# A change to a kernel

A Trainium2 kernel in raw Bass. Each change is traced through the code before it is run; then its result is given, and at the end why.

## The inputs

From the reference program:

~~~python
kernel_name = 'mk_gnn_ffn_d1_gnn_r16_0338d9'
~~~

The reference program's inputs, by name, type and shape:

~~~text
x: float32 [625, 768]
src: int32 [20000]
dst: int32 [20000]
L0_gnn_W1: float32 [768, 1024]
L0_gnn_a_src1: float32 [4, 256]
L0_gnn_a_dst1: float32 [4, 256]
L0_gnn_b1: float32 [1024]
L0_gnn_g1: float32 [1024]
L0_gnn_be1: float32 [1024]
L0_gnn_Wr1: float32 [768, 1024]
L0_gnn_br1: float32 [1024]
L0_gnn_W2: float32 [1024, 768]
L0_gnn_a_src2: float32 [1, 768]
L0_gnn_a_dst2: float32 [1, 768]
L0_gnn_b2: float32 [768]
L0_gnn_g2: float32 [768]
L0_gnn_be2: float32 [768]
L0_gnn_Wr2: float32 [1024, 768]
L0_gnn_br2: float32 [768]
L0_ffn_ln1_g: float32 [768]
L0_ffn_ln1_b: float32 [768]
L0_ffn_ln2_g: float32 [768]
L0_ffn_ln2_b: float32 [768]
L0_ffn_Wq: float32 [12, 768, 64]
L0_ffn_Wk: float32 [12, 768, 64]
L0_ffn_Wv: float32 [12, 768, 64]
L0_ffn_Wp: float32 [768, 768]
L0_ffn_bp: float32 [768]
L0_ffn_Wg: float32 [768, 8]
L0_ffn_W1: float32 [8, 768, 3072]
L0_ffn_b1: float32 [8, 3072]
L0_ffn_W2: float32 [8, 3072, 768]
L0_ffn_b2: float32 [8, 768]
~~~

## The kernel

This version passes the check below. Parts that the changes do not touch are left out, as marked.

~~~python
from contextlib import ExitStack
import concourse.bass as bass
from concourse import mybir
F32, F16, I32, U32 = mybir.dt.float32, mybir.dt.float16, mybir.dt.int32, mybir.dt.uint32
ACT = mybir.ActivationFunctionType
ALU = mybir.AluOpType
AX_X = mybir.AxisListType.X
BIG = 1e30
BANK = 512
SLOT = 2 * BANK
SLOTS = 4
def item_plan(T, HEADS, FH, FC):
    plan = [(("edges",), "D"), (("bounds",), "D")]
    plan += [(("x0T", t), "AD"[t % 2]) for t in range(T)]
    for t in range(T):
        plan += [(("xl1", t), "A"), (("count", t), "D")]
    for layer, heads in ((1, HEADS), (2, 1)):
        if layer == 2:
            for t in range(T + 1):
                if t < T:
                    plan.append((("h1T", t), "D"))
                if t >= 1:
# ... lines 23 to 60 left out
def gnn_moe_kernel(nc, x, src, dst, g_W1, g_as1, g_ad1, g_b1, g_g1, g_be1, g_Wr1, g_br1, g_W2, g_as2, g_ad2,
                   g_b2, g_g2, g_be2, g_Wr2, g_br2, ln1_g, ln1_b, ln2_g, ln2_b, Wq, Wk, Wv, Wp, bp, Wg,
                   W1, b1, W2, b2, out):
    N, D = x.shape
    NE = src.shape[0]
    P = 125
    T = N // P
    HEADS, HID = g_as1.shape
    HC = HEADS * HID
    FH, _, HS = Wq.shape
    E, _, DF = W1.shape
    KD, KH = D // 128, HC // 128
    FC = FH * HS // 128
    G, J = 40, NE // (40 * P)
    assert T * P == N and G * J * P == NE and FC * 128 == FH * HS and HS == 64
    SCALE = float(D) ** -0.5
    EPS = 1e-5
    PP, NP = P + 1, N + 1
    C, CW = 6, DF // 6
    CK = CW // 128
    assert CW == BANK and C % 2 == 0
    BR = 128
    NB = T + E - 1
# ... lines 84 to 89 left out
    hs_dram = nc.dram_tensor("sorted_tokens", [(NB + 2) * BR, D], F32, kind="Internal").ap()
    ts_dram = nc.dram_tensor("sorted_totals", [(NB + 2) * BR, D], F32, kind="Internal").ap()
    is_dram = nc.dram_tensor("sorted_ids", [(NB + 2) * BR, 1], I32, kind="Internal").ap()
    NOWHERE = 1 << 20
    with ExitStack() as ctx:
        def sem(name):
            return ctx.enter_context(nc.semaphore(name))
        SW = 6144
        area = ctx.enter_context(nc.sbuf_tensor("area", [128, 6 * SW], F32))
        TW, XW, CWD = KH * (N + 1), T * D, T * N
        low = ctx.enter_context(nc.sbuf_tensor("low", [128, TW + 2 * XW + CWD], F32))
        psum = ctx.enter_context(nc.psum_tensor("psum", [128, SLOTS * SLOT], F32))
        def A(slot, at, n, parts=128):
            return area[0:parts, slot * SW + at:slot * SW + at + n]
        def v3(ap, a):
            return ap.rearrange("p (a b) -> p a b", a=a)
        T_ = low[:, 0:TW]
        X_ = low[0:P, TW:TW + XW]
        S_ = low[0:P, TW + XW:TW + 2 * XW]
        C_ = low[0:P, TW + 2 * XW:TW + 2 * XW + CWD]
# ... lines 110 to 117 left out
        def parts(slot, n):
            return [A(slot, q * n // 2, n // 2).bitcast(F16) for q in range(2)]
        SCALE_UP = 64.0
# ... lines 121 to 123 left out
        AHEAD_G = 4
# ... lines 125 to 146 left out
        QW, KW = T * PP // 2, FC * NP // 2
# ... lines 148 to 150 left out
        QT = [[v3(q_places[2 * h + part].bitcast(F16), T) for part in range(2)] for h in range(FH)]
        KT = [v3(A(3, part * KW, KW).bitcast(F16), FC) for part in range(2)]
        Vt = [v3(A(2, part * T * D // 2, T * D // 2, P).bitcast(F16), T) for part in range(2)]
        O = v3(A(0, 0, T * D, P), T)
# ... lines 155 to 158 left out
        ROWS = 5
# ... lines 160 to 169 left out
        RING = 6
        raw = [low[:, at + q * W1W:at + (q + 1) * W1W] for at in (TW, TW + 2 * XW, TW + XW) for q in range(2)]
        assert W1W == W2W and 2 * W1W + D <= XW and 2 * W1W <= CWD
        y_o = low[:, TW + 2 * W1W:TW + 2 * W1W + D]
        xt = T_[:, 0:D]
        turned = v3(xt, KD)
        at_t = [D]
        def carve(n):
            at_t[0] += n
            assert at_t[0] <= 4400
            return T_[:, at_t[0] - n:at_t[0]]
# ... lines 181 to 184 left out
        UNITS = [(w, c, q) for s in range(1, C + 2) for w, c in ((1, s - 1), (2, s - 2)) if 0 <= c < C
                 for q in range(2)]
        U = len(UNITS)
        unit_of = {key: u for u, key in enumerate(UNITS)}
        assert U % RING == 0
        def unit_parts(u):
            w, c, q = UNITS[u]
            n = (KD if w == 1 else CK) // 2
            return [part[:, q * n:(q + 1) * n, :] for part in (w1_s if w == 1 else w2_s)[c]]
        def raw_view(u):
            return v3(raw[u % RING], (KD if UNITS[u][0] == 1 else CK) // 2)
        smalls = ctx.enter_context(nc.sbuf_tensor("smalls", [128, 528], F32))
        carved = [0]
        def small(parts, *shape, dt=F32):
            n = 1
            for k in shape:
                n *= k
            v = smalls[0:parts, carved[0]:carved[0] + n]
            carved[0] += n
            assert carved[0] <= 528
            if dt is not F32:
                v = v.bitcast(dt)
            return v3(v, shape[0]) if len(shape) == 2 else v
# ... lines 208 to 217 left out
        ids = small(128, 1, dt=U32)
        tab = small(1, 4, NB, dt=I32)
        nblocks = small(1, 1, dt=I32)
        at3 = 4096 + 2 * N + 4 * J * G
        g_i, mm_s, v_b = A(3, at3, 2, G), A(3, at3 + 2, 2, G), A(3, at3 + 4, 2 * T, G)
        first_node, touches = A(3, at3 + 14, T, G), A(3, at3 + 19, T, G)
        vm, rr, ri = A(3, at3 + 24, 1, 2 * T), A(3, at3 + 25, 2 * T, 1), A(3, at3 + 35, 2 * T, 1).bitcast(I32)
        nowhere = A(3, at3 + 45, NB + 2).bitcast(I32)
        assert at3 + 45 + NB + 2 <= SW
        at2 = [5120]
        def scratch(parts, *shape):
            n = shape[0] * (shape[1] if len(shape) == 2 else 1)
            v = A(2, at2[0], n, parts)
            at2[0] += n
            assert at2[0] <= SW
            return v3(v, shape[0]) if len(shape) == 2 else v
# ... lines 234 to 236 left out
        nblk, nblk_sum, start, active, active_sum, order, base8, junk8 = (scratch(P, E) for _ in range(8))
        block_no, match, prod, tab_f = scratch(1, NB), scratch(1, NB, E), scratch(1, NB, E), scratch(1, 4, NB)
        before = A(3, 2 * KW + N + D, PP // 2, P).bitcast(F16)[:, 0:P]
        ones16 = scratch(P, PP // 2).bitcast(F16)[:, 0:P]
# ... lines 241 to 250 left out
        act_emptied, dve_emptied = sem("act_emptied"), sem("dve_emptied")
# ... lines 252 to 264 left out
        summed = sem("summed")
# ... lines 266 to 277 left out
        turned_ok = sem("turned_ok")
        xt_in, xt_used, xtT, ht_ok = sem("xt_in"), sem("xt_used"), sem("xtT"), sem("ht_ok")
        hid_mm, hid_cp, hid_tr, hid_relu, hid_used = (sem(n) for n in ("hid_mm", "hid_cp", "hid_tr", "hid_relu", "hid_used"))
        hidhi_ok = sem("hidhi_ok")
        y_cp, y_out, rest_in = sem("y_cp"), sem("y_out"), sem("rest_in")
        tokens_drained, go = sem("tokens_drained"), sem("go")
        ids_scattered, totals_scattered = sem("ids_scattered"), sem("totals_scattered")
        sel_ok = sem("sel_ok")
        def place(name, n=SLOT, parts=128):
            s = item[name] % SLOTS
            return psum[0:parts, s * SLOT:s * SLOT + n]
        def free(pe, name):
            if item[name] >= SLOTS:
                who, n = emptied[item[name] - SLOTS]
                pe.wait_ge(act_emptied if who == "A" else dve_emptied, n)
        def done(eng, name):
            eng.wait_ge(made, item[name] + 1)
        def was_emptied(eng, name):
            who, n = emptied[item[name]]
            eng.wait_ge(act_emptied if who == "A" else dve_emptied, n)
        def tview(name, k, n, parts=128):
            return v3(place(name, k * 128, parts), k)[:, :, 0:n]
        def bcast(row, parts):
            return bass.AP(tensor=row.tensor, offset=row.offset, ap=[[0, parts], [1, row.shape[0]]])
        def spread(ap, shape, keep):
            steps = [[0, shape[1]], [0, shape[2]]]
            steps[keep - 1] = [1, shape[keep]]
            return bass.AP(tensor=ap.tensor, offset=ap.offset, ap=[[ap.ap[0][0], shape[0]], *steps])
        PARTS = ((0, 0), (0, 1), (1, 0))
        POOL_UNITS = [u for u in range(U) if u % 3 == 2]
        def wait_split(eng, a, u, back_=0):
            mine = POOL_UNITS if u in POOL_UNITS else [k for k in range(U) if k not in POOL_UNITS]
            eng.wait_ge(pool_low_ok if u in POOL_UNITS else dve_low_ok,
                        a * len(mine) + (1 + back_) * len(mine) + mine.index(u) + 1)
        def wait_chunk(eng, a, w, c):
            wait_split(eng, a, unit_of[w, c, 1])
            if (unit_of[w, c, 1] in POOL_UNITS) != (unit_of[w, c, 0] in POOL_UNITS):
                wait_split(eng, a, unit_of[w, c, 0])
        HALVES = (slice(0, 64), slice(64, 128))
        AHEAD, PER_STEP = 3, U // (C + 2)
        assert U % (C + 2) == 0
        def slice_(convert, a, b, k):
            for u in range(k * PER_STEP, (k + 1) * PER_STEP):
                convert(a, b, u)
        def expert_blocks(eng, convert, first_tokens, block_steps, block_end):
            blocks = eng.value_load(nblocks[0:1, 0:1], min_val=1, max_val=NB)
            first_tokens(0)
            for k in range(AHEAD):
                slice_(convert, 0, 0, k)
            with eng.Fori(0, blocks) as b:
                e = eng.value_load(tab[0:1, 0, bass.ds(b, 1)], min_val=0, max_val=E - 1)
                a = eng.value_load(tab[0:1, 1, bass.ds(b, 1)], min_val=0, max_val=E - 1)
                is_first = eng.value_load(tab[0:1, 2, bass.ds(b, 1)], min_val=0, max_val=1)
                new_next = eng.value_load(tab[0:1, 3, bass.ds(b, 1)], min_val=0, max_val=1)
                SPLIT = C + 2 - AHEAD
                with eng.If(is_first > 0):
                    for s_ in range(SPLIT):
                        block_steps(b, e, s_)
                        slice_(convert, a, b, s_ + AHEAD)
                with eng.Else():
                    for s_ in range(SPLIT):
                        block_steps(b, e, s_)
                with eng.If(new_next > 0):
                    for s_ in range(SPLIT, C + 2):
                        block_steps(b, e, s_)
                        slice_(convert, a + 1, b + 1, s_ - SPLIT)
                with eng.Else():
                    for s_ in range(SPLIT, C + 2):
                        block_steps(b, e, s_)
                block_end(b)
        block = ctx.enter_context(nc.Block())
        @block.sync
        def _(sp):
            sp.dma_start(edge_i[:, 0, :], src.rearrange("(g n) -> g n", g=G)).then_inc(edges_in, 16)
            sp.dma_start(edge_i[:, 1, :], dst.rearrange("(g n) -> g n", g=G)).then_inc(edges_in, 16)
            for t in range(T):
                sp.dma_start(tok[:, t, :], x[t * P:(t + 1) * P, :]).then_inc(x_in, 16)
            sp.dma_start(w1_g, g_W1.rearrange("(k p) n -> p k n", p=128)).then_inc(w1g_in, 16)
            sp.dma_start(wr1_g, g_Wr1.rearrange("(k p) n -> p k n", p=128)).then_inc(wr1g_in, 16)
            for r, a in zip(row_a, (g_as1, g_ad1)):
                sp.dma_start(r, bcast(a.rearrange("h c -> (h c)"), P)).then_inc(arows1_in, 16)
            for n, a in (("br1", g_br1), ("b1", g_b1), ("g1", g_g1), ("be1", g_be1)):
                sp.dma_start(row1[n], bcast(a, P)).then_inc(rows1_in, 16)
            for i, a in enumerate((ln1_g, ln1_b, ln2_g, ln2_b)):
                sp.dma_start(cols[:, i, :], a.rearrange("(k p) -> p k", p=128),
                             allow_slow_non_contiguous=True).then_inc(small_in, 16)
            sp.dma_start(wg_s[:, :, :], Wg.rearrange("(k p) e -> p k e", p=128)).then_inc(small_in, 16)
            done(sp, ("count", T - 1))
            sp.dma_start(v3(staged, KH), g_W2.rearrange("(k p) n -> p k n", p=128)).then_inc(w2g_in, 16)
            sp.wait_ge(g_low, 1)
            sp.dma_start(v3(staged, KH), g_Wr2.rearrange("(k p) n -> p k n", p=128)).then_inc(wr2g_in, 16)
            sp.wait_ge(epi_c, T)
            for n, a in (("br2", g_br2), ("b2", g_b2), ("g2", g_g2), ("be2", g_be2)):
                sp.dma_start(row2[n], bcast(a, P)).then_inc(rows2_in, 16)
            for r, a in zip(row_a2, (g_as2, g_ad2)):
                sp.dma_start(r, bcast(a.rearrange("h c -> (h c)"), P)).then_inc(arows2_in, 16)
            def load_heads(whole, W, signal):
                for k in range(KD):
                    sp.dma_start(v3(whole, KD)[:, k, :].rearrange("p (h s) -> p h s", h=FH),
                                 W[:, k * 128:(k + 1) * 128, :].rearrange("h p s -> p h s")).then_inc(signal, 16)
# ... lines 378 to 393 left out
            sp.wait_ge(routed, 1)
            blocks = sp.value_load(nblocks[0:1, 0:1], min_val=1, max_val=NB)
            sp.wait_ge(summed, T)
            with sp.Fori(0, blocks) as b:
                e = sp.value_load(tab[0:1, 0, bass.ds(b, 1)], min_val=0, max_val=E - 1)
                a = sp.value_load(tab[0:1, 1, bass.ds(b, 1)], min_val=0, max_val=E - 1)
                is_first = sp.value_load(tab[0:1, 2, bass.ds(b, 1)], min_val=0, max_val=1)
                with sp.If(is_first > 0):
                    for u, (w, c, q) in enumerate(UNITS):
# ... lines 403 to 408 left out
                        if w == 1:
                            half_chunk = W1[bass.ds(e, 1), q * D // 2:(q + 1) * D // 2, c * CW:(c + 1) * CW]
                        else:
                            half_chunk = W2[bass.ds(e, 1), c * CW + q * CW // 2:c * CW + (q + 1) * CW // 2, :]
                        sp.dma_start(raw_view(u), half_chunk.rearrange("a (k p) n -> p (a k) n", p=128))\
                            .then_inc(raw_in[u % RING], 16)
        @block.gpsimd
        def _(pool):
            n = [0]
            def link(ins):
                n[0] += 1
                ins.then_inc(pstep, 1)
                pool.wait_ge(pstep, n[0])
# ... lines 422 to 436 left out
            zeros = zero16.bitcast(F32)
            zsrc = bass.AP(tensor=zeros.tensor, offset=zeros.offset, ap=[[zeros.ap[0][0], 128], [0, NB + 2], [1, 256]])
            for rows in (hs_dram, ts_dram):
                for c in range(0, D, 256):
                    pool.dma_start(rows.rearrange("(q p) n -> p q n", p=BR)[:, :, c:c + 256],
                                   zsrc).then_inc(padded, 16)
            link(pool.iota(token_id, pattern=[[P, T]], base=0, channel_multiplier=1))
            link(pool.memset(ids, NOWHERE))
            link(pool.memset(nowhere, NOWHERE))
            pool.dma_start(is_dram.rearrange("(p q) n -> p (q n)", p=BR), nowhere).then_inc(padded, 16)
            norms = [0]
            def inverse_root(t0, t1):
                norms[0] += 1
                pool.wait_ge(var_ok, norms[0])
                link(pool.tensor_scalar(rstd[:, t0:t1], mv[:, t0:t1, 1], EPS, None, ALU.add))
                pool.tensor_tensor(rstd[:, t0:t1], rstd[:, t0:t1], half[:, t0:t1], ALU.pow).then_inc(rstd_ok, 1)
            inverse_root(0, T)
            def split(loaded, n, whole, high_low):
                pool.wait_ge(loaded, n)
                link(pool.tensor_scalar(whole, whole, SCALE_UP, None, ALU.mult))
                link(pool.tensor_copy(high_low[0], whole))
                pool.tensor_tensor(high_low[1], whole, high_low[0], ALU.subtract).then_inc(weights_split, 1)
# ... lines 459 to 488 left out
            link(pool.memset(zero8, 0.0))
            link(pool.iota(block_no, pattern=[[1, NB]], base=0, channel_multiplier=0, allow_small_or_imprecise_dtypes=True))
            link(pool.iota(iota8, pattern=[[1, E]], base=0, channel_multiplier=0, allow_small_or_imprecise_dtypes=True))
            pool.iota(desc8, pattern=[[-1, E]], base=E, channel_multiplier=0,
                      allow_small_or_imprecise_dtypes=True).then_inc(consts, 1)
            for q in range(2):
                rows = slice(q * KD * D // 2, (q + 1) * KD * D // 2)
                split(wp_in, 32, wp_staged[q], [part[:, rows] for part in wp_parts])
            done(pool, ("OT", 0))
            pool.memset(A(2, 0, T * 64 + D), 0.0).then_inc(zeroed, 1)
            for t in range(T):
                inverse_root(t, t + 1)
            pool.wait_ge(padded, 32 * (D // 256) + 16)
            pool.wait_ge(ln_done["n2"], T)
            pool.wait_ge(routed, 1)
            for t in range(T):
                pool.indirect_dma_start(hs_dram, bass.IndirectOffsetOnAxis(ap=pos_i[:, t:t + 1], axis=0),
                                        n2[:, t, :], None).then_inc(scattered, 16)
            for t in range(T):
                pool.indirect_dma_start(is_dram, bass.IndirectOffsetOnAxis(ap=pos_i[:, t:t + 1], axis=0),
                                        token_id[:, t:t + 1], None).then_inc(ids_scattered, 16)
            was_emptied(pool, ("b2sum", T - 1))
            for t in range(T):
                pool.indirect_dma_start(ts_dram, bass.IndirectOffsetOnAxis(ap=pos_i[:, t:t + 1], axis=0),
                                        total[:, t, :], None).then_inc(totals_scattered, 16)
            pool.wait_ge(scattered, 16 * T)
            pool.wait_ge(summed, T)
            link(pool.memset(y_o, 0.0))
            def low_unit(a, u):
                high_, low_ = unit_parts(u)
                pool.wait_ge(high_ok, a * U + (u + 1))
                pool.tensor_tensor(low_, raw_view(u), high_, ALU.subtract).then_inc(pool_low_ok, 1)
            def send_rows():
                pool.indirect_dma_start(out, bass.IndirectOffsetOnAxis(ap=ids, axis=0), y_o, None,
                                        bounds_check=N - 1, oob_is_err=False).then_inc(y_out, 16)
            pool.sem_inc(pool_low_ok, len(POOL_UNITS))
            blocks = pool.value_load(nblocks[0:1, 0:1], min_val=1, max_val=NB)
            with pool.Fori(0, blocks) as b:
                a = pool.value_load(tab[0:1, 1, bass.ds(b, 1)], min_val=0, max_val=E - 1)
                is_first = pool.value_load(tab[0:1, 2, bass.ds(b, 1)], min_val=0, max_val=1)
                early = AHEAD * PER_STEP
                with pool.If(is_first > 0):
                    for u in POOL_UNITS:
                        if u < early:
                            low_unit(a, u)
                pool.wait_ge(y_cp, b + 1)
                pool.sem_inc(go, 1)
                send_rows()
                with pool.If(is_first > 0):
                    for u in POOL_UNITS:
                        if u >= early:
                            low_unit(a, u)
            blocks = pool.value_load(nblocks[0:1, 0:1], min_val=1, max_val=NB)
            pool.wait_ge(y_cp, blocks + 1)
            pool.sem_inc(go, 1)
            send_rows()
            pool.wait_ge(y_out, blocks * 16 + 16)
            pool.sem_inc(go, 1)
        @block.scalar
        def _(act):
            last = [-1]
            def emptied_by(name, ins):
                assert plan[item[name]][1] == "A" and item[name] > last[0]
                last[0] = item[name]
                ins.then_inc(act_emptied, 1)
            def copy(name, dst, src):
                done(act, name)
                emptied_by(name, act.activation(dst, src, ACT.Copy))
# ... lines 557 to 560 left out
            def no_edge(d):
                act.wait_ge(counted, d + 1)
                act.activation(absent[:, d, :], counts[:, d, :], ACT.Relu, scale=-BIG, bias=big).then_inc(absent_ok, 1)
            for d in range(T):
                lo = act.value_load(ri[0:1, 2 * d + 1:2 * d + 2], min_val=0, max_val=G - 1)
                groups = act.value_load(ri[0:1, 2 * d:2 * d + 1], min_val=1, max_val=G)
                if d:
                    done(act, ("count", d - 1))
                act.sem_inc(distance_ok[d], 1)
                act.sem_inc(src_act_ready[d], 1)
                with act.Fori(0, groups) as i:
                    act.wait_ge(src_act_ready[d], i + 1)
                    act.activation(distance[:, 0:N], iota16[:, 0:N], ACT.Abs, scale=-1.0,
                                   bias=eT[:, 0, J - 1, bass.ds(lo + i, 1)]).then_inc(distance_ok[d], 1)
                    act.wait_ge(distance_ok[d], i + 2)
                    act.sem_inc(act_turn, 1)
                    act.wait_ge(oh_used[d], i + 1)
                    act.activation(oh_src[:, bass.ds(i % AHEAD_G * (J * NP) + (J - 1) * NP, N)], distance[:, 0:N],
                                   ACT.Relu, scale=-1.0, bias=ones[0:P, 0:1]).then_inc(src_act_ready[d], 1)
                copy(("xl1", d), xl1[:, d, :], place(("xl1", d), HC, P))
# ... lines 581 to 583 left out
            def xl2_copy(t):
                done(act, ("xl2", t))
                emptied_by(("xl2", t), act.activation(xl2[:, t, :], place(("xl2", t), D, P), ACT.Copy, scale=1.0 / SCALE_UP))
            def graph_high(loaded, high_low):
                act.wait_ge(loaded, 16)
                act.activation(high_low[0], staged, ACT.Copy, scale=SCALE_UP).then_inc(g_high, 1)
            for layer, heads in ((1, HEADS), (2, 1)):
# ... lines 591 to 602 left out
                for i in range(n + 2):
                    g = before_ + i
                    def probT_copy():
                        if i >= 4:
                            done(act, ("agg", layer, i - 4))
                        copy(("probT", layer, i - 2), probT[i % 2], tview(("probT", layer, i - 2), T, P, P))
                    def source_row(h):
                        copy(("src_row", layer, h), src_row[h % 2], place(("src_row", layer, h), N, P))
                    if i < n:
# ... lines 612 to 614 left out
                        if t == 0:
                            was_emptied(act, ("src_row", layer, h))
                        if i >= 4:
                            done(act, ("probT", layer, i - 4))
# ... lines 619 to 628 left out
            def V_high(t):
                done(act, ("V", t))
                act.activation(Vt[0][:, t, :], place(("V", t), D, P), ACT.Copy, scale=1.0 / SCALE_UP).then_inc(part_high, 1)
            def weights_high(loaded, whole, high_low):
                act.wait_ge(loaded, 16 * KD)
                act.activation(high_low[0], whole, ACT.Copy, scale=SCALE_UP).then_inc(w_high, 1)
# ... lines 635 to 637 left out
            for t in range(T):
# ... lines 639 to 647 left out
                emptied_by(("hT", t), ins)
                was_emptied(act, ("hT", t))
                act.activation(hT[0][:, :, t * P:(t + 1) * P], raw_, ACT.Copy).then_inc(hT_high, 1)
                if t >= 1:
# ... lines 652 to 666 left out
            for i in range(n + 3):
# ... lines 668 to 674 left out
                if i < n:
                    was_emptied(act, ("score", i))
                    if i >= 4:
                        was_emptied(act, ("pv", i - 4))
                    w = (i // FH + 1) * P
                    act.activation(abuf[i % ROWS][:, 0:w], abuf[i % ROWS][:, 0:w], ACT.Exp, scale=-1.0,
# ... lines 681 to 697 left out
            act.wait_ge(routed, 1)
            act.sem_inc(hid_cp, 2)
            def high_part(a, b, u):
                w, c, q = UNITS[u]
                if c == C - 1:
                    act.wait_ge(scattered, 16 * T)
                if c == 2:
                    done(act, ("b2sum", T - 1))
                act.wait_ge(raw_in[u % RING], a * (U // RING * 16) + (u // RING + 1) * 16)
                act.wait_ge(hid_mm if w == 1 else hid_used, b * C + (c + 1))
                act.activation(unit_parts(u)[0], raw_view(u), ACT.Copy).then_inc(high_ok, 1)
            def tokens_high(b):
                act.wait_ge(turned_ok, b + 1)
                act.wait_ge(hid_mm, b * C + C)
                act.activation(ht[0], turned, ACT.Copy).then_inc(hthi_ok, 1)
            def block_steps(b, e, s_):
                if s_ < C:
                    act.wait_ge(hid_mm, b * C + (C + s_ + 1))
                    act.wait_ge(hid_tr, b * C + (s_ + 1))
                    act.activation(hid[s_ % 2], psum[:, (s_ % 2) * BANK:(s_ % 2 + 1) * BANK],
                                   ACT.Copy).then_inc(hid_cp, 1)
                if s_ == 4:
                    act.wait_ge(ids_scattered, 16 * T)
                    act.wait_ge(totals_scattered, 16 * T)
                    act.wait_ge(y_out, b * 16 + 16)
                    act.dma_start(y_o, ts_dram[bass.ds(b * BR, BR), :]).then_inc(rest_in, 16)
                    act.dma_start(ids, is_dram.bitcast(U32)[bass.ds(b * BR, BR), :]).then_inc(rest_in, 16)
                if s_ == C:
                    tokens_high(b + 1)
                if 1 <= s_ <= C:
                    c = s_ - 1
                    act.wait_ge(relu_ok, b * C + (c + 1))
                    act.wait_ge(hid_used, b * C + (C + c - 1))
                    act.activation(hidT[c % 2][0], v3(relu, CK), ACT.Copy).then_inc(hidhi_ok, 1)
            def block_end(b):
                act.wait_ge(ht_ok, b + 2)
                act.dma_start(xt, hs_dram[bass.ds(b * BR + 2 * BR, BR), :]).then_inc(xt_in, 16)
            act.wait_ge(scattered, 16 * T)
            act.dma_start(xt, hs_dram[0:BR, :]).then_inc(xt_in, 16)
            def first_tokens(b):
                tokens_high(b)
                act.wait_ge(ht_ok, b + 1)
                act.dma_start(xt, hs_dram[BR:2 * BR, :]).then_inc(xt_in, 16)
            expert_blocks(act, high_part, first_tokens, block_steps, block_end)
            blocks = act.value_load(nblocks[0:1, 0:1], min_val=1, max_val=NB)
            act.wait_ge(xt_in, blocks * 16 + 32)
            act.sem_inc(tokens_drained, 1)
        @block.vector
        def _(dve):
            n = [0]
            def link(ins):
                n[0] += 1
                ins.then_inc(step, 1)
                dve.wait_ge(step, n[0])
            last = [-1]
            def emptied_by(name, ins):
                assert plan[item[name]][1] == "D" and item[name] > last[0]
                last[0] = item[name]
                ins.then_inc(dve_emptied, 1)
            norms = [0]
            def variance(view, width, t0=0, t1=T):
                for t in range(t0, t1):
                    for q in range(2):
                        ins = dve.bn_stats(stats[:, t, 6 * q:6 * q + 6], view[:, t, q * width // 2:(q + 1) * width // 2])
                link(ins)
                for t in range(t0, t1):
                    ins = dve.bn_aggr(mv[:, t, :], stats[:, t, :])
                ins.then_inc(var_ok, 1)
                norms[0] += 1
                dve.wait_ge(rstd_ok, norms[0])
            def normal(out_, in_, t):
                return dve.tensor_scalar(out_, in_, mv[:, t, 0:1], rstd[:, t:t + 1], ALU.subtract, ALU.mult)
# ... lines 770 to 778 left out
            for q in range(2):
                link(dve.tensor_scalar(v3(v_b, T)[:, :, q], touches, g_i[:, q:q + 1], None, ALU.mult))
            dve.sem_inc(bounds_v, 1)
            done(dve, ("edges",))
            dve.tensor_reduce(vm, place(("edges",))[0:2 * T, BANK:BANK + G], AX_X, ALU.max).then_inc(bounds_v, 1)
            emptied_by(("edges",), dve.tensor_copy(
                eT[:, :, :, 0:G], place(("edges",), 2 * J * G, P).rearrange("p (a j g) -> p a j g", a=2, j=J)))
            done(dve, ("bounds",))
            emptied_by(("bounds",), dve.tensor_copy(rr, place(("bounds",), 2 * T, 1)))
            was_emptied(dve, ("bounds",))
            rv = rr.rearrange("p (d a) -> p a d", a=2)
            link(dve.tensor_scalar(rv[:, 1, :], rv[:, 1, :], -1.0, float(G), ALU.mult, ALU.add))
# ... lines 791 to 803 left out
            def attention_values(layer, t, heads, width, xl, rows):
                was_emptied(dve, (f"xl{layer}", t))
                for h in range(heads):
                    for q, (row, a, sign) in enumerate(zip(rows, (a_src, a_dst), (1.0, -1.0))):
                        junk = TW + (2 * h + q) * width
                        ins = dve.tensor_tensor_reduce(low[0:P, junk:junk + width], xl[:, t, h * width:(h + 1) * width],
                                                       row[:, h * width:(h + 1) * width], sign, 0.0, ALU.mult,
                                                       ALU.add, a[:, t, h:h + 1])
                link(ins)
            for d in range(T):
                lo = dve.value_load(ri[0:1, 2 * d + 1:2 * d + 2], min_val=0, max_val=G - 1)
                groups = dve.value_load(ri[0:1, 2 * d:2 * d + 1], min_val=1, max_val=G)
                columns = iota16[:, P * d:P * d + P]
                columns = bass.AP(tensor=columns.tensor, offset=columns.offset, ap=[columns.ap[0], [0, J], [1, P]])
                with dve.Fori(0, groups) as i:
                    dve.wait_ge(oh_used[d], i + 1)
                    dve.sem_inc(dve_turn, 1)
                    dve.tensor_tensor(v3(oh_dst[:, bass.ds(i % AHEAD_G * (J * 128), J * 128)], J)[:, :, 0:P], columns,
                                      eT[:, 1, :, bass.ds(lo + i, 1)].broadcast_to([P, J, P]), ALU.is_equal)
                    for j in range(J - 1):
                        ins = dve.tensor_scalar(oh_src[:, bass.ds(i % AHEAD_G * (J * NP) + j * NP, N)], iota16[:, 0:N],
                                                eT[:, 0, j, bass.ds(lo + i, 1)], None, ALU.is_equal)
                    ins.then_inc(oh_ready[d], 1)
                attention_values(1, d, HEADS, HID, xl1, row_a)
                done(dve, ("count", d))
                emptied_by(("count", d), dve.tensor_copy(counts[:, d, :], place(("count", d), N, P)))
                was_emptied(dve, ("count", d))
                diag = counts[:, d, P * d:P * d + P]
                dve.tensor_tensor(diag, diag, ident[0:P, 0:P], ALU.add).then_inc(counted, 1)
            diag_src = low[0:P, TW + XW + CWD:TW + XW + CWD + N]
            def source_diagonals(layer, h):
                if (layer, h) != (1, 0):
                    done(dve, ("src_row", *((layer, h - 1) if h else (1, HEADS - 1))))
                for t in range(T):
                    ins = dve.tensor_scalar(diag_src[:, t * P:(t + 1) * P], ident[0:P, 0:P], a_src[:, t, h:h + 1],
                                            None, ALU.mult)
                ins.then_inc(row_ok, 1)
            def graph_attention(layer, heads, width, agg, bias_row):
                n_, before_ = heads * T, 0 if layer == 1 else HEADS * T
                source_diagonals(layer, 0)
                for i in range(n_ + 3):
# ... lines 845 to 863 left out
                    if i >= 3:
# ... lines 865 to 868 left out
                        emptied_by(("agg", layer, i - 3), dve.scalar_tensor_tensor(
                            out=agg[:, t, h * width:(h + 1) * width], in0=place(("agg", layer, i - 3), width, P),
                            scalar=rinv[:, q], in1=bias_row[:, h * width:(h + 1) * width], op0=ALU.mult, op1=ALU.add))
                was_emptied(dve, ("agg", layer, n_ - 1))
            dve.wait_ge(padded, 32 * (D // 256) + 16)
            dve.wait_ge(rows1_in, 64)
# ... lines 875 to 879 left out
            def graph_low(n, high_low):
                dve.wait_ge(g_high, n)
                dve.scalar_tensor_tensor(out=high_low[1], in0=staged, scalar=SCALE_UP, in1=high_low[0], op0=ALU.mult,
                                         op1=ALU.subtract).then_inc(g_low, 1)
# ... lines 884 to 906 left out
            def weights_low(n, whole, high_low):
                dve.wait_ge(w_high, n)
                dve.scalar_tensor_tensor(out=high_low[1], in0=whole, scalar=SCALE_UP, in1=high_low[0], op0=ALU.mult,
                                         op1=ALU.subtract).then_inc(w_low, 1)
            def hT_lows(t):
                dve.wait_ge(hT_high, t + 1)
                columns = slice(t * P, (t + 1) * P)
                dve.tensor_tensor(hT[1][:, :, columns], v3(hT_raw[t % 2], KD), hT[0][:, :, columns],
                                  ALU.subtract).then_inc(hT_low, 1)
# ... lines 916 to 933 left out
            def V_low(t):
                dve.wait_ge(part_high, t + 1)
                emptied_by(("V", t), dve.scalar_tensor_tensor(
                    out=Vt[1][:, t, :], in0=place(("V", t), D, P), scalar=1.0 / SCALE_UP, in1=Vt[0][:, t, :],
                    op0=ALU.mult, op1=ALU.subtract))
# ... lines 939 to 997 left out
            for t in range(T):
                done(dve, ("proj", t))
                emptied_by(("proj", t), dve.scalar_tensor_tensor(
                    out=tok[:, t, :], in0=place(("proj", t), D, P), scalar=1.0 / SCALE_UP, in1=tok[:, t, :],
                    op0=ALU.mult, op1=ALU.add))
                was_emptied(dve, ("proj", t))
                link(dve.tensor_tensor(tok[:, t, :], tok[:, t, :], bp_row, ALU.add))
                variance(tok, D, t, t + 1)
                normal(n2[:, t, :], tok[:, t, :], t).then_inc(ln_done["n2"], 1)
                dve.tensor_tensor(total[:, t, :], total[:, t, :], tok[:, t, :], ALU.add).then_inc(summed, 1)
            was_emptied(dve, ("gate", T - 1))
            def by_token(ap):
                return bass.AP(tensor=ap.tensor, offset=ap.offset, ap=[ap.ap[0], [1, T], [0, E]])
# ... lines 1011 to 1017 left out
            emptied_by(("rank",), dve.tensor_copy(cum, v3(place(("rank",), (T + 1) * E, P), T + 1)))
            was_emptied(dve, ("rank",))
            number = cum[:, T, :]
            link(dve.tensor_scalar(nblk, number, 0.0, None, ALU.is_gt))
            for q in range(1, T):
                link(dve.scalar_tensor_tensor(out=nblk, in0=number, scalar=float(q * BR), in1=nblk,
                                              op0=ALU.is_gt, op1=ALU.add))
            link(dve.tensor_scalar(active, nblk, 0.0, None, ALU.is_gt))
# ... lines 1026 to 1028 left out
            link(dve.tensor_tensor(order, active_sum, active, ALU.subtract))
            link(dve.tensor_scalar(base8, start, float(BR), None, ALU.mult))
            for t in range(T):
                link(dve.tensor_tensor(cum[:, t, :], cum[:, t, :], base8, ALU.add))
# ... lines 1033 to 1035 left out
            def over(ap, keep):
                return spread(ap, (1, NB, E), keep)
            link(dve.tensor_tensor(match, over(block_no, 1), over(start, 2), ALU.is_ge))
            link(dve.tensor_tensor(prod, over(block_no, 1), over(nblk_sum, 2), ALU.is_lt))
# ... lines 1040 to 1045 left out
            link(dve.tensor_reduce(tab_f[:, 2, :], prod, AX_X, ALU.add))
            link(dve.tensor_copy(tab_f[:, 3, NB - 1:NB], zero8[0:1, 0:1]))
            link(dve.tensor_copy(tab_f[:, 3, 0:NB - 1], tab_f[:, 2, 1:NB]))
            link(dve.tensor_copy(tab, tab_f))
            dve.tensor_copy(nblocks, nblk_sum[0:1, E - 1:E]).then_inc(routed, 1)
            done(dve, ("selT",))
            emptied_by(("selT",), dve.tensor_copy(v3(selT, T)[0:E, :, 0:P], tview(("selT",), T, P, E)))
            for t in range(T):
                done(dve, ("b2sum", t))
                dve.wait_ge(summed, T)
                emptied_by(("b2sum", t), dve.tensor_tensor(total[:, t, :], place(("b2sum", t), D, P), total[:, t, :], ALU.add))
            dve.sem_inc(hid_relu, 2)
            dve.sem_inc(dve_low_ok, U - len(POOL_UNITS))
            def low_part(a, b, u):
                if u not in POOL_UNITS:
                    high_, low_ = unit_parts(u)
                    dve.wait_ge(high_ok, a * U + (u + 1))
                    dve.tensor_tensor(low_, raw_view(u), high_, ALU.subtract).then_inc(dve_low_ok, 1)
            def turn_in(b):
                dve.wait_ge(xt_used, b + 1)
                for k in range(KD):
                    ins = dve.tensor_scalar(turned[:, k, :], psum[:, 6 * BANK + k * BR:6 * BANK + (k + 1) * BR],
                                            cols[:, 2, k:k + 1], cols[:, 3, k:k + 1], ALU.mult, ALU.add)
                ins.then_inc(turned_ok, 1)
            def tokens_low(b):
                dve.wait_ge(hthi_ok, b + 1)
                dve.tensor_tensor(ht[1], turned, ht[0], ALU.subtract).then_inc(ht_ok, 1)
            def first_tokens(b):
                turn_in(b)
                tokens_low(b)
            def block_steps(b, e, s_):
                if s_ == 3:
                    turn_in(b + 1)
                if 1 <= s_ <= C:
                    c = s_ - 1
                    dve.wait_ge(hid_tr, b * C + (c + 3))
                    dve.wait_ge(hidhi_ok, b * C + (c + 1))
                    dve.wait_ge(hid_relu, b * C + (c + 2))
                    for j in range(CK):
                        ins = dve.tensor_scalar(
                            relu[:, j * BR:(j + 1) * BR], psum[:, (2 + c % 2) * BANK + j * BR:(2 + c % 2) * BANK + (j + 1) * BR],
                            b1T[:, bass.ds(e * (C * CK) + (c * CK + j), 1)], 0.0, ALU.add, ALU.max)
                    ins.then_inc(relu_ok, 1)
                    if c == C - 1:
                        tokens_low(b + 1)
                    dve.wait_ge(hidhi_ok, b * C + (c + 2))
                    dve.tensor_tensor(hidT[c % 2][1], v3(relu, CK), hidT[c % 2][0],
                                      ALU.subtract).then_inc(hid_relu, 1)
            def block_end(b):
                dve.wait_ge(hid_used, b * C + 2 * C)
                dve.wait_ge(rest_in, b * 32 + 32)
                dve.tensor_tensor(v3(y_o, 2), v3(psum[:, 4 * BANK:6 * BANK], 2)[:, :, 0:D // 2], v3(y_o, 2),
                                  ALU.add).then_inc(y_cp, 1)
            dve.sem_inc(hidhi_ok, 1)
            dve.sem_inc(y_cp, 1)
            expert_blocks(dve, low_part, first_tokens, block_steps, block_end)
        @block.tensor
        def _(pe):
            def turn(name, k, tile):
                free(pe, name)
                w = tile.shape[-1] // k
                parts = tile.shape[0]
                for q in range(k):
                    ins = pe.transpose(place(name)[0:w, q * 128:q * 128 + parts], tile[:, q * w:(q + 1) * w],
                                       ident[0:parts, 0:parts])
                ins.then_inc(made, 1)
            def product(name, k, left, right, width, parts):
                free(pe, name)
                at = 0
                while at < width:
                    w = min(BANK, width - at)
                    for q in range(k):
                        ins = pe.matmul(place(name)[0:parts, at:at + w], left(q), right(q)[:, at:at + w],
                                        start=(q == 0), stop=(q == k - 1))
                    at += w
                ins.then_inc(made, 1)
            pe.wait_ge(bounds_v, 1)
            out_e = place(("edges",))
            for a in range(2):
                for j in range(J):
                    pe.transpose(out_e[0:P, (a * J + j) * G:(a * J + j + 1) * G], edge_f[:, a, P * j:P * j + P],
                                 ident[0:G, 0:G])
            pe.transpose(out_e[0:2 * T, BANK:BANK + G], v_b, ident[0:G, 0:G]).then_inc(made, 1)
            pe.wait_ge(bounds_v, 2)
            pe.transpose(place(("bounds",))[0:1, 0:2 * T], vm, ident[0:2 * T, 0:2 * T]).then_inc(made, 1)
# ... lines 1131 to 1133 left out
            pe.wait_ge(w1g_in, 16)
            was_emptied(pe, ("x0T", T - 1))
            was_emptied(pe, ("x0T", T - 2))
            pe.wait_ge(bounds_r, 1)
            for d in range(T):
                pe.sem_inc(oh_used[d], AHEAD_G)
                product(("xl1", d), KD, lambda k: aT6[:, k, d * P:(d + 1) * P], lambda k: w1_g[:, k, :], HC, P)
                groups = pe.value_load(ri[0:1, 2 * d:2 * d + 1], min_val=1, max_val=G)
                free(pe, ("count", d))
                low_, high = place(("count", d))[0:P, 0:BANK], place(("count", d))[0:P, BANK:N]
                pe.matmul(low_, zero16[:, 0:P], zero16[:, 0:BANK], start=True, stop=False)
                pe.matmul(high, zero16[:, 0:P], zero16[:, 0:N - BANK], start=True, stop=False)
                with pe.Fori(0, groups) as i:
                    pe.wait_ge(oh_ready[d], i + 1)
                    pe.wait_ge(src_act_ready[d], i + 2)
                    for j in range(J):
                        targets = oh_dst[:, bass.ds(i % AHEAD_G * (J * 128) + j * 128, P)]
                        at = i % AHEAD_G * (J * NP) + j * NP
                        pe.matmul(low_, targets, oh_src[:, bass.ds(at, BANK)], start=False, stop=False)
                        ins = pe.matmul(high, targets, oh_src[:, bass.ds(at + BANK, N - BANK)], start=False, stop=False)
                    ins.then_inc(oh_used[d], 1)
                pe.matmul(low_, zero16[:, 0:P], zero16[:, 0:BANK], start=False, stop=True)
                pe.matmul(high, zero16[:, 0:P], zero16[:, 0:N - BANK], start=False, stop=True).then_inc(made, 1)
            def graph_attention(layer, heads, width, xl):
                n_, before_ = heads * T, 0 if layer == 1 else HEADS * T
                for i in range(n_ + 2):
                    if i == 0 or (i % T == T - 2 and i // T + 1 < heads):
                        name = ("src_row", layer, (i + 2) // T)
                        free(pe, name)
                        pe.wait_ge(row_ok, (i + 2) // T + 1 + (HEADS if layer == 2 else 0))
                        for c0, c1 in [(t * P, (t + 1) * P) for t in range(T - 1)] + [(N - P, BANK), (BANK, N)]:
                            ins = pe.matmul(place(name)[0:P, c0:c1], ones[0:P, 0:P],
                                            low[0:P, TW + XW + CWD + c0:TW + XW + CWD + c1], start=True, stop=True)
# ... lines 1167 to 1170 left out
                    if i >= 2:
                        h = (i - 2) // T
                        was_emptied(pe, ("probT", layer, i - 2))
                        product(("agg", layer, i - 2), T, lambda k: probT[i % 2][:, k, :],
                                lambda k: xl[:, k, h * width:(h + 1) * width], width, P)
# ... lines 1176 to 1180 left out
            def by_h1(name, t, high_low):
                product((name, t), 3 * KH, lambda k: h1T[PARTS[k % 3][0]][:, k // 3, t * P:(t + 1) * P],
                        lambda k: v3(high_low[PARTS[k % 3][1]], KH)[:, k // 3, :], D, P)
            for t in range(T + 1):
# ... lines 1185 to 1187 left out
                if t >= 1:
                    was_emptied(pe, ("h1T", t - 1))
                    by_h1("xl2", t - 1, w2_parts)
            graph_attention(2, 1, D, xl2)
# ... lines 1192 to 1203 left out
            def turned_product(name, c, high_low):
                product((name, c), 3 * KD,
                        lambda k: v3(high_low[PARTS[k % 3][0]], KD)[:, k // 3, c * 128:(c + 1) * 128],
                        lambda k: hT[PARTS[k % 3][1]][:, k // 3, 0:N], N, 128)
# ... lines 1208 to 1211 left out
            for c in range(FC):
                turned_product("KT", c, wk_parts)
            was_emptied(pe, ("QT", FC - 1))
            was_emptied(pe, ("KT", FC - 1))
            n_ = T * FH
            for i in range(n_ + 3):
# ... lines 1218 to 1225 left out
                if i >= 3:
                    t, h = divmod(i - 3, FH)
                    if i == 3:
                        was_emptied(pe, ("V", T - 1))
                    was_emptied(pe, ("attT", i - 3))
                    product(("pv", i - 3), 3 * (t + 1), lambda k: attT[(i - 3) % 2][PARTS[k % 3][0]][:, k // 3, 0:P],
                            lambda k: Vt[PARTS[k % 3][1]][:, k // 3, h * HS:(h + 1) * HS], HS, P)
# ... lines 1233 to 1272 left out
            def turn_tokens(b):
                pe.wait_ge(xt_in, b * 16 + 16)
                for k in range(KD):
                    ins = pe.transpose(psum[:, 6 * BANK + k * BR:6 * BANK + (k + 1) * BR],
                                       xt[:, k * 128:(k + 1) * 128], ident)
                ins.then_inc(xt_used, 1)
            turn_tokens(0)
            with pe.Fori(0, blocks) as b:
                a = pe.value_load(tab[0:1, 1, bass.ds(b, 1)], min_val=0, max_val=E - 1)
                def first_product(c):
                    if c == 0:
                        pe.wait_ge(ht_ok, b + 1)
                    wait_chunk(pe, a, 1, c)
                    pe.wait_ge(hid_cp, b * C + (c + 1))
                    for k in range(KD):
                        for x_, w_ in PARTS:
                            ins = pe.matmul(psum[:, (c % 2) * BANK:(c % 2 + 1) * BANK], ht[x_][:, k, :],
                                            w1_s[c][w_][:, k, :], start=(k == 0 and x_ + w_ == 0),
                                            stop=(k == KD - 1 and x_ == 1))
                    ins.then_inc(hid_mm, 1)
                def turn_hidden(c):
                    pe.wait_ge(hid_cp, b * C + (c + 3))
                    pe.wait_ge(hid_relu, b * C + (c + 1))
                    for j in range(CK):
                        ins = pe.transpose(psum[:, (2 + c % 2) * BANK + j * BR:(2 + c % 2) * BANK + (j + 1) * BR],
                                           hid[c % 2][:, j * 128:(j + 1) * 128], ident)
                    ins.then_inc(hid_tr, 1)
                def second_product(c):
                    wait_chunk(pe, a, 2, c)
                    pe.wait_ge(hid_relu, b * C + (c + 3))
                    if c == 0:
                        pe.wait_ge(y_cp, b + 1)
                    for j in range(CK):
                        for x_, w_ in PARTS:
                            for q in range(2):
                                ins = pe.matmul(psum[:, (4 + q) * BANK:(4 + q) * BANK + D // 2],
# ... lines 1309 to 1311 left out
                                                stop=(c == C - 1 and j == CK - 1 and x_ == 1))
                    ins.then_inc(hid_used, 1)
                for s_ in range(C + 2):
                    if s_ < C:
# ... lines 1316 to 1322 left out
_INS = ['x', 'src', 'dst', 'L0_gnn_W1', 'L0_gnn_a_src1', 'L0_gnn_a_dst1', 'L0_gnn_b1', 'L0_gnn_g1', 'L0_gnn_be1',
# ... lines 1324 to 1327 left out
_OUTS = [((625, 768), 'float32')]
def kernel(**inputs):
# ... lines 1330 to 1335 left out
    for name in _INS:
        a = _np.ascontiguousarray(inputs[name])
        arrays[f"in_{name}_dram"] = a
        args.append(nc.dram_tensor(f"in_{name}_dram", a.shape, _mybir.dt.from_np(a.dtype), kind="ExternalInput").ap())
    for i, (shape, dtype) in enumerate(_OUTS):
        dt = _mybir.dt.from_np(_np.dtype(dtype))
        args.append(nc.dram_tensor(f"out_{i}_dram", shape, dt, kind="ExternalOutput").ap())
# ... lines 1343 to 1347 left out
~~~

## The check

Each version is built for the chip and then run in the instruction-level simulator with its race detector on. The run must end, and the outputs must be finite and agree with the reference within bounds. A version can fail by a data race, a semaphore race, a deadlock, NaN or inf, wrong values, a read of memory that it has not written, or a refusal by the build. The simulator fills memory that was never written with NaN and refuses most reads of bytes that still belong to an earlier tile.

## Change 1, to the kernel above

~~~diff
--- before.py
+++ after.py
@@ -319,7 +319,7 @@
         def slice_(convert, a, b, k):
             for u in range(k * PER_STEP, (k + 1) * PER_STEP):
                 convert(a, b, u)
-        def expert_blocks(eng, convert, first_tokens, block_steps, block_end):
+        def expert_blocks(eng, convert, first_tokens, block_steps):
             blocks = eng.value_load(nblocks[0:1, 0:1], min_val=1, max_val=NB)
             first_tokens(0)
             for k in range(AHEAD):
@@ -344,7 +344,6 @@
                 with eng.Else():
                     for s_ in range(SPLIT, C + 2):
                         block_steps(b, e, s_)
-                block_end(b)
         block = ctx.enter_context(nc.Block())
         @block.sync
         def _(sp):
@@ -513,7 +512,7 @@
                                         total[:, t, :], None).then_inc(totals_scattered, 16)
             pool.wait_ge(scattered, 16 * T)
             pool.wait_ge(summed, T)
-            link(pool.memset(y_o, 0.0))
+            pool.memset(y_o, 0.0).then_inc(rest_in, 32)
             def low_unit(a, u):
                 high_, low_ = unit_parts(u)
                 pool.wait_ge(high_ok, a * U + (u + 1))
@@ -722,23 +721,23 @@
                     act.wait_ge(y_out, b * 16 + 16)
                     act.dma_start(y_o, ts_dram[bass.ds(b * BR, BR), :]).then_inc(rest_in, 16)
                     act.dma_start(ids, is_dram.bitcast(U32)[bass.ds(b * BR, BR), :]).then_inc(rest_in, 16)
-                if s_ == C:
-                    tokens_high(b + 1)
                 if 1 <= s_ <= C:
                     c = s_ - 1
                     act.wait_ge(relu_ok, b * C + (c + 1))
                     act.wait_ge(hid_used, b * C + (C + c - 1))
                     act.activation(hidT[c % 2][0], v3(relu, CK), ACT.Copy).then_inc(hidhi_ok, 1)
-            def block_end(b):
-                act.wait_ge(ht_ok, b + 2)
-                act.dma_start(xt, hs_dram[bass.ds(b * BR + 2 * BR, BR), :]).then_inc(xt_in, 16)
+                if s_ == C:
+                    tokens_high(b + 1)
+                if s_ == C + 1:
+                    act.wait_ge(ht_ok, b + 2)
+                    act.dma_start(xt, hs_dram[bass.ds(b * BR + 2 * BR, BR), :]).then_inc(xt_in, 16)
             act.wait_ge(scattered, 16 * T)
             act.dma_start(xt, hs_dram[0:BR, :]).then_inc(xt_in, 16)
             def first_tokens(b):
                 tokens_high(b)
                 act.wait_ge(ht_ok, b + 1)
                 act.dma_start(xt, hs_dram[BR:2 * BR, :]).then_inc(xt_in, 16)
-            expert_blocks(act, high_part, first_tokens, block_steps, block_end)
+            expert_blocks(act, high_part, first_tokens, block_steps)
             blocks = act.value_load(nblocks[0:1, 0:1], min_val=1, max_val=NB)
             act.wait_ge(xt_in, blocks * 16 + 32)
             act.sem_inc(tokens_drained, 1)
@@ -1076,6 +1075,8 @@
             def block_steps(b, e, s_):
                 if s_ == 3:
                     turn_in(b + 1)
+                if s_ == 1:
+                    add_rest(b)
                 if 1 <= s_ <= C:
                     c = s_ - 1
                     dve.wait_ge(hid_tr, b * C + (c + 3))
@@ -1086,19 +1087,21 @@
                             relu[:, j * BR:(j + 1) * BR], psum[:, (2 + c % 2) * BANK + j * BR:(2 + c % 2) * BANK + (j + 1) * BR],
                             b1T[:, bass.ds(e * (C * CK) + (c * CK + j), 1)], 0.0, ALU.add, ALU.max)
                     ins.then_inc(relu_ok, 1)
-                    if c == C - 1:
-                        tokens_low(b + 1)
                     dve.wait_ge(hidhi_ok, b * C + (c + 2))
                     dve.tensor_tensor(hidT[c % 2][1], v3(relu, CK), hidT[c % 2][0],
                                       ALU.subtract).then_inc(hid_relu, 1)
-            def block_end(b):
-                dve.wait_ge(hid_used, b * C + 2 * C)
+                    if c == C - 1:
+                        tokens_low(b + 1)
+            def add_rest(b):
+                dve.wait_ge(hid_used, b * C + C)
                 dve.wait_ge(rest_in, b * 32 + 32)
                 dve.tensor_tensor(v3(y_o, 2), v3(psum[:, 4 * BANK:6 * BANK], 2)[:, :, 0:D // 2], v3(y_o, 2),
                                   ALU.add).then_inc(y_cp, 1)
             dve.sem_inc(hidhi_ok, 1)
-            dve.sem_inc(y_cp, 1)
-            expert_blocks(dve, low_part, first_tokens, block_steps, block_end)
+            dve.memset(psum[:, 4 * BANK:6 * BANK], 0.0)
+            expert_blocks(dve, low_part, first_tokens, block_steps)
+            blocks = dve.value_load(nblocks[0:1, 0:1], min_val=1, max_val=NB)
+            add_rest(blocks)
         @block.tensor
         def _(pe):
             def turn(name, k, tile):
~~~

### Trace

1. Hunks in order.
 - `expert_blocks` loses its `block_end` argument and call.
 - Pool: `link(pool.memset(y_o, 0.0))` becomes `pool.memset(y_o, 0.0).then_inc(rest_in, 32)`. Touches `y_o`, `pstep`, `rest_in`.
 - Scalar: `tokens_high(b + 1)` moves behind the `hidhi_ok` activation of step C. The `xt` load moves from `block_end` to step C + 1. Touches `ht[0]`, `xt`, `ht_ok`, `xt_in`.
 - Vector: `add_rest(b)` runs at step 1, and `tokens_low(b + 1)` moves behind the `hid_relu` increment. `block_end` becomes `add_rest` with wait `hid_used >= b*C + C`.
 - Vector: `dve.sem_inc(y_cp, 1)` is replaced by a memset of PSUM banks 4 and 5, and `add_rest(blocks)` follows the loop.

2. Constants: C = 6, U = 24, PER_STEP = 3, AHEAD = 3, SPLIT = 5, and pool units are 2, 5, 8, and so on to 23. The initial value of `hid_used` is in lines left out. The scalar wait `hid_used, b * C + (C + c - 1)` reads 6 at b = 0, c = 1, before the tensor queue can have finished `second_product(0)`, since that needs `hid_relu >= 3`. The passing code therefore starts it at 6. The old `block_end(0)` waited for 12, all six products of block 0, which agrees.

3. `y_cp` counts. Before: 1 from the `sem_inc`, then 2 after block 0. After: `add_rest(0)` gives 1 in block 0, `add_rest(1)` gives 2 in block 1, and `add_rest(blocks)` gives blocks + 1. Pool waits `y_cp, b + 1` in the loop and `blocks + 1` at the end. The tensor queue waits `y_cp, b + 1` before `second_product(0)`. Every target is reached by the same logical add, shifted.

4. `rest_in` counts. Pool gives 32. Scalar step 4 of block b gives 32 more. `add_rest(0)` needs 32, met by the memset. `add_rest(1)` needs 64, met by block 0's two DMAs. `add_rest(blocks)` needs 32*blocks + 32, the exact final sum. Could block 0's DMAs meet the first wait instead of the memset? They wait `y_out >= 16`, which needs the first `send_rows`, which needs `y_cp >= 1`, which follows `add_rest(0)`, which already saw 32. The increments are ordered, so no wait can be met by a different one.

5. Is 32 on a Pool compute instruction allowed? The Trainium skill, in its DMA rules, says to dedicate a semaphore to DMA and have it 0 at first DMA use. In its key constraints it gives compute increments as 1. Here `rest_in` is 32 at first DMA use, and it is not dedicated. The arithmetic stays in multiples of 16 and DMA completion adds to the count, so no wait is misled. Whether the builder enforces either rule is not shown. This stays as a residual build risk.

6. First send. `ids` is memset to NOWHERE under `link`, and the send drops out-of-range rows. `y_o` is zero plus the zeroed banks. The removed `pstep` wait had ordered the memset before `send_rows`. That order now runs memset, `rest_in`, `add_rest(0)`, `y_cp`, then the pool wait. No later `link` on Pool depends on the skipped count.

7. Deadlock in block 0. The tensor queue runs its first products with no `y_cp` wait. Vector step 0 converts units 9 and 10; step 1 calls `add_rest(0)` with `hid_used` = 6 and `rest_in` = 32 met. Pool does units 2, 5, 8, waits `y_cp >= 1`, sends, then does 11 and later. Could unit 11 be needed before step 1 on Vector? Unit 11's raw slot (5) is reused by unit 17, which Scalar converts at its step 2 (slice 5). Vector's `add_rest` at step 1 needs neither. No cycle.

8. Middle block b = 3. `add_rest(3)` waits `hid_used >= 24`, which is 6 + 18, all products of blocks 0 to 2. It waits `rest_in >= 128`, which is 32 + 3*32. Block 2's step 4 loads wait `y_out >= 48`, the send of pool iteration 2, gated by `y_cp >= 3` from block 2's step 1. Pool's early units of iteration 3 come before its `y_cp` wait, so Scalar and Vector can convert units 0 to 8 at the end of block 2. The ring advances.

9. Reuse of `y_o` and `ids`. Block b's step 4 loads overwrite them only after the send of iteration b completed. Vector adds only after both loads. The last send follows `y_cp = blocks + 1`. Closed by `act.wait_ge(y_out, b * 16 + 16)`.

10. PSUM banks 4 and 5. `add_rest(b)` reads them after the previous products. `second_product(0)` writes only after `y_cp >= b + 1`. Banks 0 to 3 and 6 onward serve the other work at that time.

11. Reordering at s_ = 6. Vector: relu 5, `relu_ok`, wait `hidhi_ok`, low part, `hid_relu`, then `tokens_low(b + 1)` waiting `hthi_ok >= b + 2`. Scalar: wait `relu_ok`, activation with `hidhi_ok`, then `tokens_high(b + 1)`. The two orders agree. `tokens_high` needs `turned_ok >= b + 2` from Vector step 3 and `hid_mm` of all first products, so `ht[0]` is free.

12. `xt` load at s_ = 7 waits `ht_ok >= b + 2`, set in Vector step 6 before that step's conversions. `xt` and `turned` share bytes, and that wait covers the last read. Step 7 exists in both branches, so the load is issued once per block. The total stays blocks + 2, matching `xt_in, blocks * 16 + 32`.

13. New memset of banks 4 and 5 followed by the read in `add_rest(0)`, both on Vector. The memset has no increment. The Trainium skill warns that a same-engine read after write is unsafe without a semaphore. Later `turn_in(0)` increments `turned_ok`, Scalar waits for it and increments `hthi_ok`, and `tokens_low(0)` waits on that before step 1. Vector is strict FIFO and the memset precedes the marked instruction, as with the `link` of only the last `bn_stats`. The read is ordered.

14. The same memset against earlier users of slot 2. The printed end of Vector's item work is the `b2sum` loop, whose reads are Vector's own. `done(dve, ("b2sum", t))` orders the tensor writes before them. The memset then overwrites a bank Vector has read, with no wait between. Other printed code waits in a similar write-after-read, as in `dve.wait_ge(hid_relu, b * C + (c + 2))` for `relu`. The Trainium skill states that a next Vector operation does not start until the pipe empties, though one that is not held starts earlier; likely the earlier reads have been taken. Whether the detector demands a semaphore here is not shown, and `item_plan` is partly left out. This is the main remaining doubt. The memset is fp32 into PSUM, legal for Vector.

15. Weighing. All counters close at block 0, a middle block and the end, and no cycle appears. The riskiest new access is the memset of banks 4 and 5. Its read is closed by the wait on `hthi_ok` in `tokens_low(0)`, and its write-after-read rests on Vector's order alone. The 32 on `rest_in` is a lesser build risk. The forecast is a pass, with a data race as the likeliest failure.

Verdict before the run: it passes the check (chance of passing: 62 in 100).

### Result

The version failed with a data race.

~~~text
RaceCondition: Single-core race (core 0)
WRITE(psum) without proper synchronization with prior op READ(psum) which is DVE instruction #1054, but this WRITE is only synchronized with DVE instructions through #1053.
Prior Instruction I-4183 : DVE TensorTensor wait:S[summed]>=5 out=[dt.float32@low_set+9616:[[15813, 125], [1, 768]]] in=[dt.float32@psum_set+2048:[[4096, 125], [1, 768]], dt.float32@low_set+9616:[[15813, 125], [1, 768]]] op=AluOpType.add  update:S[dve_emptied]++1
Current Instruction I-4196 : DVE Memset out=[dt.float32@psum_set+2048:[[4096, 128], [1, 1024]]] mode=Const constant=0 
~~~

## Trying a fix

Step 14 names this access: instruction I-4196, the memset at psum_set+2048, overwrites what I-4183 (#1054), the b2sum addition for t = 1, reads, while ordered only through #1053. Vector issue order does not count. The repair must wait for `dve_emptied` before the memset; `was_emptied` on the last b2sum item does.

~~~diff
--- before.py
+++ after.py
@@ -1099,4 +1099,5 @@
                                   ALU.add).then_inc(y_cp, 1)
             dve.sem_inc(hidhi_ok, 1)
+            was_emptied(dve, ("b2sum", T - 1))
             dve.memset(psum[:, 4 * BANK:6 * BANK], 0.0)
             expert_blocks(dve, low_part, first_tokens, block_steps)
~~~

Every b2sum addition increments `dve_emptied`, so the wait for the last one covers #1054 and needs no engine that waits on Vector. No count changes. The memset still carries no increment of its own; its read in `add_rest(0)` rests on the later `turned_ok` increment, returned through `hthi_ok`. A hidden fault in that read or in the moved `rest_in` and `y_cp` protocol is the remaining risk, smaller than the gain. Chance of passing: 84 in 100.

The patched version passed the check.

The run confirms that a Vector wait on `dve_emptied` before the memset clears the race, and that the moved loads and adds also pass; the patched version was not run on a chip. The patch cures the fault for the check. It gives up no part of the change, only the memset's freedom to start before the last `b2sum` add ends. "for t = 1" rests on left-out lines and is likely, not shown. The try's "must wait for `dve_emptied`" is too strict: any semaphore path from an increment by that add, or by a later Vector compute instruction, to a Vector wait before the memset would also order it.

## Why change 1 failed

The rule, from the message, is that a Vector write after a Vector read of the same bytes needs a semaphore path or an explicit drain in this check; an increment that leads to no Vector wait, directly or through another engine, gives none.

The passing kernel had no Vector memset there. Its first writer was `second_product`, behind `hid_relu` increments by later Vector operations.

On the chip, harm is unlikely. The Vector queue is strict FIFO and, if the add is the one for t = 1, those for t = 2, 3 and 4 stand between (not run).

On a chip. Only the checker objects to this; by the code and the pages no harm to the result on a chip follows (not run).

The trace in hindsight. Step 14 went wrong. It wrote that the memset overwrites the bank "with no wait between", then let it pass because "a next Vector operation does not start until the pipe empties". That speaks of timing on the chip, not of a path that the detector credits.

The printed code showed the checker's demand. `was_emptied(dve, ("rank",))` and `was_emptied(dve, ("proj", t))` are waits of Vector on its own increments, though there a Vector read of the copied or added data follows. Step 14 itself cited the write-after-read wait `dve.wait_ge(hid_relu, b * C + (c + 2))` before `relu` is rewritten. In the failing version the `b2sum` loop has no such wait after it.

Step 15 ranked this as the likeliest failure yet forecast a pass.

Step 5's residual risk is closed for this check: the patched version still has `then_inc(rest_in, 32)` and passed. The counts in steps 3, 4 and 8 stand. Step 2's first reason for `hid_used` starting at 6 does not hold: Vector's c = 0 work already brings `hid_relu` to 3, so `second_product(0)` may finish before Scalar's wait at c = 1. The old `block_end(0)` wait for 12 does support the value.

To carry over. When a change adds a Vector write to a region that earlier Vector instructions read, look before it for an explicit drain of Vector, or for a Vector wait that an increment by the reader, or by a later Vector compute instruction, leads to, directly or through another engine. Vector's queue order does not satisfy this race detector, even for a write after a read.
